# A change to a kernel

A Trainium2 kernel in Tile for eight cores. Each change is traced through the code before it is run; then its result is given, and at the end why.

## The inputs

From the reference program:

~~~python
kernel_name = 'mk_flamingo_gated_d1_seqx_r4_9298f4'
~~~

The reference program's inputs, by name, type and shape, before any split over the cores:

~~~text
x: bfloat16 [1, 2048, 256]
ctx_1024: bfloat16 [1, 1601, 256]
g_xattn: bfloat16 [1]
g_ffn: bfloat16 [1]
L0_xattn_Wq: bfloat16 [256, 256]
L0_xattn_bq: bfloat16 [256]
L0_xattn_Wk: bfloat16 [256, 256]
L0_xattn_bk: bfloat16 [256]
L0_xattn_Wv: bfloat16 [256, 256]
L0_xattn_bv: bfloat16 [256]
L0_xattn_Wo: bfloat16 [256, 256]
L0_xattn_bo: bfloat16 [256]
L0_ffn_router_weight: bfloat16 [8, 256]
L0_ffn_gate_up_proj: bfloat16 [8, 256, 256]
L0_ffn_down_proj: bfloat16 [8, 256, 128]
L0_ffn_shared_gate_w: bfloat16 [512, 256]
L0_ffn_shared_up_w: bfloat16 [512, 256]
L0_ffn_shared_down_w: bfloat16 [256, 512]
L0_ffn_shared_expert_gate_w: bfloat16 [1, 256]
~~~

## The kernel

This version passes the check below.

~~~python
import contextlib
import numpy as np
import concourse.bass as bass
import concourse.tile as tile
from concourse import mybir
from concourse.masks import make_identity
BF = mybir.dt.bfloat16
F32 = mybir.dt.float32
U32 = mybir.dt.uint32
ACT = mybir.ActivationFunctionType
ALU = mybir.AluOpType
ET = mybir.EngineType
NK = 1601
NKT = 13
H = 16
KCH = [(0, 256), (256, 768), (768, 1280), (1280, 1601)]
FILL0 = {
    1: [("k", 1, 0), ("k", 1, 1)],
    3: [("v", 0), ("v", 1)],
    5: [("k", 2, 0)],
    7: [("k", 2, 1), ("v", 2)],
    9: [("v", 3)],
    11: [("k", 3, 0), ("v", 4)],
    13: [("k", 3, 1)],
    15: [("v", 5), ("q0",)],
    17: [("v", 6), ("q1", 0)],
    19: [("q1", 1), ("late",)],
}
COLS = {"k": 1024, "v": 1024, "q0": 256, "q1": 256, "late": 32}
STEPS1 = {23: 1, 24: 1, 27: 1, 29: 2, 31: 2, 33: 2, 35: 1, 36: 1, 37: 1, 39: 2}
DEN_LO, DEN_HI = 1e-30, 1e30
WARM_HEAD = (5, 1, 2)
WARM_COLS = 1550
WARM_O = {20: 1, 22: 2, 23: 1, 25: 1, 26: 1, 41: 2}
WARM_END = 3
WARM_TAIL = (8, 2, 6, 4)
def input_shard_spec():
    return {"x": (None, ("core_a", "core_b", "hbm"), None)}
def kernel(tc, ins, outs):
    nc = tc.nc
    out = outs[0]
    x = ins["x"]
    ctx = ins["ctx_1024"]
    es = contextlib.ExitStack()
    with es:
        es.enter_context(tc.manual_schedule(engines={ET.Pool, ET.PE, ET.DVE, ET.Activation}))
        W = es.enter_context(tc.sbuf_pool(name="w", bufs=1))
        wk = es.enter_context(tc.sbuf_pool(name="wk", bufs=2))
        PP = es.enter_context(tc.sbuf_pool(name="pp", bufs=6))
        PO = es.enter_context(tc.psum_pool(name="po", bufs=2))
        ps_es = contextlib.ExitStack()
        PS = ps_es.enter_context(tc.psum_pool(name="ps", bufs=1))
        def wt(shape, dt, name):
            return W.tile(shape, dt, name=name)
        xs = wt([128, 2, 256], BF, "xs")
        nc.sync.dma_start(xs[:], x[0].rearrange("(t p) f -> p t f", p=128))
        wqk = wt([128, 2, 2, 256], BF, "wqk")
        nc.scalar.dma_start(wqk[:, 0], ins["L0_xattn_Wk"][:, :].rearrange("(a p) f -> p a f", p=128))
        nc.scalar.dma_start(wqk[:, 1], ins["L0_xattn_Wq"][:, :].rearrange("(a p) f -> p a f", p=128))
        WkT = wt([128, 2, 256], BF, "WkT")
        WqT = wt([128, 2, 256], BF, "WqT")
        WvT = wt([128, 2, 256], BF, "WvT")
        WoT = wt([128, 2, 272], BF, "WoT")
        ctxT = wt([128, 2, 1616], BF, "ctxT")
        WguT = wt([128, 2, 2048], BF, "WguT")
        WdT = wt([128, 1, 2048], BF, "WdT")
        WsgT = wt([128, 2, 512], BF, "WsgT")
        WsuT = wt([128, 2, 512], BF, "WsuT")
        WsdT = wt([128, 4, 256], BF, "WsdT")
        def tdma(dst, src):
            nc.sync.dma_start_transpose(dst, src)
        tdma(ctxT[:, :, 0:256], ctx[0, 0:256, :])
        tdma(ctxT[:, :, 256:768], ctx[0, 256:768, :])
        tdma(WvT[:], ins["L0_xattn_Wv"][:, :])
        tdma(ctxT[:, :, 768:1600], ctx[0, 768:1600, :])
        tdma(WoT[:, :, 0:256], ins["L0_xattn_Wo"][:, :])
        gu = ins["L0_ffn_gate_up_proj"][:, :, :].rearrange("e i h -> (e i) h")
        tdma(WsgT[:], ins["L0_ffn_shared_gate_w"][:, :])
        tdma(WsuT[:], ins["L0_ffn_shared_up_w"][:, :])
        tdma(WguT[:, :, 0:1024], gu[0:1024])
        tdma(WguT[:, :, 1024:2048], gu[1024:2048])
        tdma(WsdT[:], ins["L0_ffn_shared_down_w"][:, :])
        tdma(WdT[:], ins["L0_ffn_down_proj"][:, :, :].rearrange("e h i -> (e h) i"))
        zz = wt([128, 512], BF, "zz")
        nc.vector.memset(zz[:], 0.0)
        ones = wt([128, 1], BF, "ones")
        nc.vector.memset(ones[:], 1.0)
        nh = wt([128, 1], F32, "nh")
        nc.vector.memset(nh[:], -0.5)
        scr = wt([128, 2], F32, "scr")
        nc.scalar.activation(scr[:, 0:1], zz[:, 0:1], ACT.Exp)
        ident = wt([128, 128], BF, "ident")
        make_identity(nc, ident[:])
        iota = np.zeros((128, 20), np.float32)
        par = (np.arange(128) // 16) % 2
        iota[:, 0] = 0.25 * (par == 0)
        iota[:, 1] = 0.25 * (par == 1)
        iota[:, 2:10] = np.arange(8)[None, :]
        iota[:, 16:20] = np.arange(128)[:, None] // 32 == np.arange(4)[None, :]
        cst = wt([128, 20], F32, "cst")
        tab = nc.inline_tensor(iota)
        nc.gpsimd.dma_start(cst[:], tab[:])
        bcol = wt([128, 2, 2], BF, "bcol")
        nc.gpsimd.dma_start(bcol[:, 0, :], ins["L0_xattn_bk"][:].rearrange("(m p) -> p m", p=128))
        nc.gpsimd.dma_start(bcol[:, 1, :], ins["L0_xattn_bq"][:].rearrange("(m p) -> p m", p=128))
        gg = wt([128, 2], BF, "gg")
        nc.gpsimd.dma_start(gg[:, 0:1], ins["g_xattn"][:].partition_broadcast(128))
        def dummy(dst, n):
            nc.tensor.matmul(dst, zz[:, 0:128], zz[:, 0:n], start=True, stop=True)
        def rstd(dst, var):
            ve = wk.tile([128, 1], F32, name="ve")
            nc.vector.tensor_scalar(ve[:], var, 1e-5, None, ALU.add)
            nc.gpsimd.tensor_tensor(dst, ve[:], nh[:], ALU.pow)
        dS = PS.tile([128, 2, 512], F32, name="sB")
        for _ in range(WARM_HEAD[0]):
            dummy(dS[:, 0, :], 512)
        mv = wt([128, 2, 2], F32, "mv")
        rs = wt([128, 2], F32, "rs")
        for t in range(2):
            st = wk.tile([128, 6], F32, name="st")
            nc.vector.bn_stats(st[:], xs[:, t, :])
            nc.vector.bn_aggr(mv[:, t, :], st[:])
            rstd(rs[:, t:t + 1], mv[:, t, 1:2])
        def xnorm(t):
            xn = wk.tile([128, 256], BF, name="xn")
            nc.vector.tensor_scalar(xn[:], xs[:, t, :], mv[:, t, 0:1], rs[:, t:t + 1], ALU.subtract, ALU.mult)
            return xn
        for c in range(2):
            tp = PO.tile([128, 2, 128], BF, name="o")
            for a in range(2):
                nc.tensor.transpose(tp[:, a, :], wqk[:, 0, a, c * 128:(c + 1) * 128], ident[:])
            nc.scalar.copy(WkT[:, c, :].rearrange("p (a f) -> p a f", a=2), tp[:])
        bkq = wt([128, 2, 2], F32, "bkq")
        nc.gpsimd.tensor_copy(bkq[:], bcol[:])
        nc.gpsimd.dma_start(gg[:, 1:2], ins["g_ffn"][:].partition_broadcast(128))
        bvb = wt([128, 256], BF, "bvb")
        nc.gpsimd.dma_start(bvb[:], ins["L0_xattn_bv"][:].partition_broadcast(128))
        V = wt([128, NKT, H, 17], BF, "V")
        nc.gpsimd.memset(V[:, :, :, 16:17], 1.0)
        identf = wt([128, 128], F32, "identf")
        nc.gpsimd.tensor_copy(identf[:], ident[:])
        bob = wt([128, 256], BF, "bob")
        nc.gpsimd.dma_start(bob[:], ins["L0_xattn_bo"][:].partition_broadcast(128))
        wr = wt([16, 256], BF, "wr")
        nc.gpsimd.dma_start(wr[0:8, :], ins["L0_ffn_router_weight"][:, :])
        nc.gpsimd.dma_start(wr[8:9, :], ins["L0_ffn_shared_expert_gate_w"][:, :])
        nc.gpsimd.dma_start(
            ctxT[:, :, 1600:1601],
            ctx[0, 1600:1601, :].rearrange("o (c p) -> p c o", p=128),
        )
        KT = wt([128, 2, 1664], BF, "KT")
        tg = wt([128, 2], F32, "tg")
        bvt = wt([128, 256], F32, "bvt")
        def kproj_mm(ch, m, dst=None):
            k0, k1 = KCH[ch]
            kp = PO.tile([128, 512], F32, name="o") if dst is None else dst
            for c in range(2):
                nc.tensor.matmul(kp[:, 0:k1 - k0], WkT[:, c, m * 128:(m + 1) * 128], ctxT[:, c, k0:k1],
                                 start=(c == 0), stop=(c == 1))
            return kp
        def kproj_ev(kp, ch, m, eng="v"):
            k0, k1 = KCH[ch]
            if eng == "v":
                nc.vector.tensor_scalar(KT[:, m, k0:k1], kp[:, 0:k1 - k0], bkq[:, 0, m:m + 1], None, ALU.add)
            else:
                nc.scalar.activation(KT[:, m, k0:k1], kp[:, 0:k1 - k0], ACT.Identity, bias=bkq[:, 0, m:m + 1])
        def vproj(i):
            kts = [kt for kt in (2 * i, 2 * i + 1) if kt < NKT]
            n = min(128, NK - kts[0] * 128)
            w = len(kts)
            vp = PO.tile([128, 2, 256], F32, name="o")
            for a, kt in enumerate(kts):
                for c in range(2):
                    nc.tensor.matmul(vp[0:n, a, :], ctxT[:, c, kt * 128:kt * 128 + n], WvT[:, c, :],
                                     start=(c == 0), stop=(c == 1))
            nc.vector.scalar_tensor_tensor(
                V[0:n, kts[0]:kts[0] + w, :, 0:16],
                vp[0:n, 0:w, :].rearrange("p a (h d) -> p a h d", d=16), tg[0:n, 0:1],
                bvt[0:n, :].rearrange("p (h d) -> p h d", d=16).unsqueeze(1).to_broadcast([n, w, 16, 16]),
                ALU.mult, ALU.add)
        xnT = wt([128, 2, 256], BF, "xnT")
        Qb = wt([128, 2, 2, 256], BF, "Qb")
        def q_in(t, xn):
            tp = PO.tile([128, 2, 128], BF, name="o")
            for c in range(2):
                nc.tensor.transpose(tp[:, c, :], xn[:, c * 128:(c + 1) * 128], ident[:])
            nc.vector.tensor_copy(xnT[:, :, t * 128:(t + 1) * 128], tp[:])
        def q_mm(t, m):
            qp = PO.tile([128, 128], F32, name="o")
            for c in range(2):
                nc.tensor.matmul(qp[:], WqT[:, c, m * 128:(m + 1) * 128], xnT[:, c, t * 128:(t + 1) * 128],
                                 start=(c == 0), stop=(c == 1))
            return qp
        def q_ev(qp, t, m):
            ts = slice(t * 128, (t + 1) * 128)
            nc.vector.scalar_tensor_tensor(
                Qb[:, m, :, ts], qp[:].unsqueeze(1).to_broadcast([128, 2, 128]), bkq[:, 1, m:m + 1],
                cst[:, 0:2].unsqueeze(2).to_broadcast([128, 2, 128]), ALU.add, ALU.mult)
        for _ in range(WARM_HEAD[1]):
            dummy(dS[:, 0, :], 512)
        tq = PS.tile([128, 4, 128], BF, name="pv")
        for c in range(2):
            for a in range(2):
                nc.tensor.transpose(tq[:, 2 * c + a, :], wqk[:, 1, a, c * 128:(c + 1) * 128], ident[:])
        nc.scalar.copy(WqT[:].rearrange("p c (a f) -> p (c a) f", a=2), tq[:])
        q_in(0, xnorm(0))
        kk = PS.tile([128, 3, 512], F32, name="sA")
        for m in range(2):
            kproj_mm(0, m, kk[:, m, :])
        for m in range(2):
            kproj_ev(kk[:, m, :], 0, m, "s")
        for m in range(2):
            q_ev(q_mm(0, m), 0, m)
        for _ in range(WARM_HEAD[2]):
            dummy(dS[:, 0, :], 512)
        xn1 = xnorm(1)
        qg = wt([128, 2], F32, "qg")
        nc.scalar.activation(tg[:, 0:1], gg[:, 0:1], ACT.Tanh)
        def gates():
            nc.vector.tensor_scalar(bvt[:], bvb[:], tg[:, 0:1], None, ALU.mult)
            nc.scalar.activation(tg[:, 1:2], gg[:, 1:2], ACT.Tanh)
            for i, v in enumerate((0.25, 0.5)):
                nc.gpsimd.tensor_scalar(qg[:, i:i + 1], tg[:, 1:2], v, None, ALU.mult)
        xb = wt([128, 2, 256], F32, "xb")
        xbc = wt([128, 256], F32, "xbc")
        wos = wt([128, 2], F32, "wos")
        wrT = wt([128, 2, 9], F32, "wrT")
        def run_fill(u):
            if u[0] == "v":
                vproj(u[1])
            elif u[0] == "k":
                kproj_ev(kproj_mm(u[1], u[2]), u[1], u[2])
            elif u[0] == "q0":
                q_in(1, xn1)
            elif u[0] == "q1":
                q_ev(q_mm(1, u[1]), 1, u[1])
            else:
                for t in range(2):
                    nc.vector.scalar_tensor_tensor(xb[:, t, :], bob[:], tg[:, 0:1], xs[:, t, :], ALU.mult, ALU.add)
                st = wk.tile([128, 6], F32, name="st")
                nc.vector.bn_stats(st[:], xb[:, 1, :])
                mvb = wk.tile([128, 2], F32, name="mvb")
                nc.vector.bn_aggr(mvb[:], st[:])
                nc.vector.tensor_scalar(xbc[:], xb[:, 1, :], mvb[:, 0:1], None, ALU.subtract)
                nc.vector.reduce_sum(wos[:], WoT[:, :, 0:256], axis=mybir.AxisListType.X)
                nc.vector.tensor_scalar(WoT[:, :, 256:257], wos[:].unsqueeze(2), 1.0 / 256, None, ALU.mult)
                wp = PO.tile([128, 2, 16], BF, name="o")
                for c in range(2):
                    nc.tensor.transpose(wp[:, c, 0:9], wr[0:9, c * 128:(c + 1) * 128], ident[0:9, 0:9])
                nc.vector.tensor_copy(wrT[:], wp[:, :, 0:9])
        SZ = {"sA": 3, "sB": 2}
        def groups(tags, partial):
            full = [(kt, j) for kt in range(NKT - 1) for j in range(4)]
            part = [(NKT - 1, j) for j in range(4)]
            gs = []
            for k, tag in enumerate(tags):
                src, w = (part, 2) if k in partial else (full, SZ[tag])
                gs.append((tag, src[:w]))
                del src[:w]
            assert not full and not part
            return gs
        def emit_s(t, tag, g):
            n = min(128, NK - g[0][0] * 128)
            nb = len(g)
            S = PS.tile([128, SZ[tag], 512], F32, name=tag)
            for m in range(2):
                for b, (kt, j) in enumerate(g):
                    r = slice(32 * j, 32 * j + 32)
                    nc.tensor.matmul(
                        S[0:n, b, m * 256:(m + 1) * 256].rearrange("p (r q) -> p r q", r=2),
                        KT[r, m, kt * 128:kt * 128 + n],
                        Qb[r, m, :, t * 128:(t + 1) * 128], start=True, stop=True)
            P = PP.tile([128, 3, 512], BF, name="P")
            nc.scalar.activation(P[0:n, 0:nb, :], S[0:n, 0:nb, :], ACT.Exp)
            return P
        pvs = {}
        def emit_pv(t, g, P, first, last):
            if first:
                pvs[t] = PS.tile([128, 512], F32, name="pv")
            pv = pvs[t]
            k, tot = 0, 4 * len(g)
            for b, (kt, j) in enumerate(g):
                n = min(128, NK - kt * 128)
                for c4 in range(4):
                    h = (c4 // 2) * 8 + 2 * j + (c4 % 2)
                    nc.tensor.matmul(pv[:, h * 17:(h + 1) * 17], P[0:n, b, c4 * 128:(c4 + 1) * 128],
                                     V[0:n, kt, h, :], start=(first and k == 0),
                                     stop=(last and k == tot - 1), skip_group_check=True)
                    k += 1
        def warm_pv(t, k):
            for _ in range(k):
                nc.tensor.matmul(pvs[t][:, 272:512], zz[:, 0:128], zz[:, 0:240], start=False, stop=False,
                                 skip_group_check=True)
        mines = [wt([128, 256], BF, "mine0"), wt([128, 258], BF, "mine1")]
        cnt = wt([128, 2], F32, "cnt")
        def in_range(t, dn):
            ge = wk.tile([128, 16], F32, name="ge")
            nc.vector.tensor_scalar(ge[:], dn, DEN_LO, None, ALU.is_ge)
            ok = wk.tile([128, 16], F32, name="ok")
            nc.vector.scalar_tensor_tensor(ok[:], dn, DEN_HI, ge[:], ALU.is_le, ALU.mult)
            nc.vector.reduce_sum(cnt[:, t:t + 1], ok[:], axis=mybir.AxisListType.X)
            if t == 1:
                nc.vector.tensor_tensor(mines[1][:, 256:258], cnt[:, 0:1].to_broadcast([128, 2]),
                                        cnt[:, 1:2].to_broadcast([128, 2]), ALU.add)
        def ffn(pv, xbt, dst, tail, warm, t=None):
            sc = 1 if tail else 0
            pvv = pv[:, 0:272].rearrange("p (h e) -> p h e", e=17)
            den = wk.tile([128, 16], F32, name="den")
            rec = wk.tile([128, 16], F32, name="rec")
            nc.vector.reciprocal(rec[:], pvv[:, :, 16])
            att = wk.tile([128, 16, 16], F32, name="att")
            nc.vector.tensor_tensor(att[:], pvv[:, :, 0:16], rec[:].unsqueeze(2).to_broadcast([128, 16, 16]), ALU.mult)
            nc.vector.tensor_copy(den[:], pvv[:, :, 16])
            yield 0
            warm(0)
            af = att[:].rearrange("p h d -> p (h d)")
            tp = PO.tile([128, 2, 128], F32, name="o")
            for c in range(2):
                nc.tensor.transpose(tp[:, c, :], af[:, c * 128:(c + 1) * 128], identf[:])
            aH = wk.tile([128, 2, 128], BF, name="aH")
            aL = wk.tile([128, 2, 128], BF, name="aL")
            nc.vector.tensor_copy(aH[:], tp[:])
            nc.vector.tensor_tensor(aL[:], tp[:], aH[:], ALU.subtract)
            if t is not None:
                in_range(t, den[:])
            yield 256
            warm(1)
            wo = PO.tile([128, 256], F32, name="o")
            for k, a in enumerate((aH, aL)):
                for c in range(2):
                    nc.tensor.matmul(wo[:], a[:, c, :], WoT[:, c, 0:256], start=(k == 0 and c == 0),
                                     stop=(k == 1 and c == 1))
            x1 = wk.tile([128, 256], F32, name="x1")
            nc.vector.tensor_tensor(x1[:], wo[:], xbt, ALU.add)
            st = wk.tile([128, 6], F32, name="st")
            nc.vector.bn_stats(st[:], x1[:])
            mv2 = wk.tile([128, 2], F32, name="mv2")
            nc.vector.bn_aggr(mv2[:], st[:])
            rs2 = wk.tile([128, 1], F32, name="rs2")
            rstd(rs2[:], mv2[:, 1:2])
            xn2 = wk.tile([128, 256], BF, name="xn2")
            nc.vector.tensor_scalar(xn2[:], x1[:], mv2[:, 0:1], rs2[:], ALU.subtract, ALU.mult)
            xn2f = wk.tile([128, 256], F32, name="xn2f")
            nc.vector.tensor_scalar(xn2f[:], x1[:], mv2[:, 0:1], rs2[:], ALU.subtract, ALU.mult)
            yield 1024
            warm(2)
            tp2 = PO.tile([128, 2, 128], BF, name="o")
            for c in range(2):
                nc.tensor.transpose(tp2[:, c, :], xn2[:, c * 128:(c + 1) * 128], ident[:])
            xT = wk.tile([128, 2, 128], BF, name="xT")
            nc.vector.tensor_copy(xT[:], tp2[:])
            tp3 = PO.tile([128, 2, 128], F32, name="o")
            for c in range(2):
                nc.tensor.transpose(tp3[:, c, :], xn2f[:, c * 128:(c + 1) * 128], identf[:])
            xTf = wk.tile([128, 2, 128], F32, name="xTf")
            if tail:
                nc.scalar.copy(xTf[:], tp3[:])
            else:
                nc.vector.tensor_copy(xTf[:], tp3[:])
            yield 512
            actT = wk.tile([128, 12, 128], BF, name="actT")
            cwb = []
            wv = wk.tile([128, 1], F32, name="wv")
            x1s = wk.tile([128, 256], F32, name="x1s")
            lg = wk.tile([128, 2], F32, name="lg")
            mf = wk.tile([128, 2], F32, name="mf")
            th2 = wk.tile([128, 2], F32, name="th2")
            cwh = wk.tile([128, 8], BF, name="cwh")
            AB = wk.tile([128, 4, 8], F32, name="AB")
            def router_a():
                lp = PO.tile([128, 16], F32, name="o")
                for c in range(2):
                    nc.tensor.matmul(lp[:, 0:9], xTf[:, c, :], wrT[:, c, :], start=(c == 0), stop=(c == 1))
                mx = wk.tile([128, 8], F32, name="mx")
                mi = wk.tile([128, 8], U32, name="mi")
                nc.vector.max(mx[:], lp[:, 0:8])
                nc.vector.tensor_tensor(lg[:, 0:1], mx[:, 1:2], mx[:, 0:1], ALU.subtract)
                nc.vector.max_index(mi[:], mx[:], lp[:, 0:8])
                nc.vector.tensor_copy(lg[:, 1:2], lp[:, 8:9])
                nc.scalar.activation(th2[:], lg[:, 0:2], ACT.Tanh, scale=0.5)
                nc.vector.tensor_copy(mf[:], mi[:, 0:2])
                nc.vector.tensor_tensor(AB[:, 0:2, :], cst[:, 2:10].unsqueeze(1).to_broadcast([128, 2, 8]),
                                        mf[:].unsqueeze(2).to_broadcast([128, 2, 8]), ALU.is_equal)
                nc.vector.tensor_tensor(AB[:, 2, :], AB[:, 0, :], AB[:, 1, :], ALU.add)
                nc.vector.tensor_tensor(AB[:, 3, :], AB[:, 1, :], AB[:, 0, :], ALU.subtract)
            def router_b():
                nc.vector.scalar_tensor_tensor(cwh[:], AB[:, 3, :], th2[:, 0:1], AB[:, 2, :], ALU.mult, ALU.add)
                nc.vector.tensor_scalar(wv[:], th2[:, 1:2], 1.0, qg[:, sc:sc + 1], ALU.add, ALU.mult)
            def bcast(i):
                cb = PO.tile([128, 4, 128], F32, name="o")
                for k in range(4):
                    e = 4 * i + k
                    nc.tensor.matmul(cb[:, k, :], cwh[:, e:e + 1].to_broadcast([128, 128]), ident[:],
                                     start=True, stop=True)
                cwb.append(cb)
            def down(fs, ks, lo=0, hi=99):
                for n, k in enumerate(ks):
                    if not lo <= n < hi:
                        continue
                    rhs = WdT[:, 0, k * 256:(k + 1) * 256] if k < 8 else WsdT[:, k - 8, :]
                    nc.tensor.matmul(fs, actT[:, k, :], rhs, start=(n == 0), stop=(n == len(ks) - 1))
            if t is None:
                act = wk.tile([128, 12, 128], BF, name="act")
                def token_mm(w, o):
                    T = PO.tile([128, 512], F32, name="o")
                    for c in range(2):
                        nc.tensor.matmul(T[:], xT[:, c, :], w[:, c, o:o + 512], start=(c == 0), stop=(c == 1))
                    return T
                def glu(o, G, U, shp):
                    th = wk.tile([128, 512], BF, name="thx")
                    thv = th[:, 0:shp[0] * 128].rearrange("p (e f) -> p e f", f=128)
                    nc.scalar.activation(thv, G, ACT.Tanh, scale=0.5)
                    a = wk.tile([128, 4, 128], F32, name="a4")
                    nc.vector.scalar_tensor_tensor(a[:, 0:shp[0], :], thv, 1.0, G, ALU.add, ALU.mult)
                    nc.vector.tensor_tensor(o, a[:, 0:shp[0], :], U, ALU.mult)
                router_a()
                router_b()
                for p in range(4):
                    T = token_mm(WguT, p * 512)[:].rearrange("p (e g f) -> p e g f", e=2, g=2)
                    b2 = wk.tile([128, 2, 128], F32, name="b2")
                    glu(b2[:], T[:, :, 0, :], T[:, :, 1, :], (2,))
                    nc.vector.tensor_tensor(act[:, 2 * p:2 * p + 2, :], b2[:],
                                            cwh[:, 2 * p:2 * p + 2].unsqueeze(2).to_broadcast([128, 2, 128]), ALU.mult)
                G, U = token_mm(WsgT, 0), token_mm(WsuT, 0)
                glu(act[:, 8:12, :], G[:].rearrange("p (e f) -> p e f", f=128), U[:].rearrange("p (e f) -> p e f", f=128), (4,))
                for b in range(3):
                    T = PO.tile([128, 4, 128], BF, name="o")
                    for k in range(4):
                        nc.tensor.transpose(T[:, k, :], act[:, 4 * b + k, :], ident[:])
                    nc.vector.tensor_copy(actT[:, 4 * b:4 * b + 4, :], T[:])
                fs = PO.tile([128, 256], F32, name="o")
                down(fs[:], range(8, 12))
                nc.vector.scalar_tensor_tensor(x1s[:], fs[:], wv[:], x1[:], ALU.mult, ALU.add)
                fe = PO.tile([128, 256], F32, name="o")
                down(fe[:], range(8))
                nc.vector.scalar_tensor_tensor(dst, fe[:], qg[:, sc:sc + 1], x1s[:], ALU.mult, ALU.add)
            elif not tail:
                bx = wk.tile([128, 8, 128], F32, name="bx")
                def gu_unit(p):
                    T = PO.tile([128, 4, 128], F32, name="o")
                    if p < 4:
                        ws = [(WguT, (2 * p + i) * 256 + 128 * k) for k in range(2) for i in range(2)]
                    else:
                        ws = [(w, (p - 4) * 256 + 128 * i) for w in (WsgT, WsuT) for i in range(2)]
                    for s, (w, o) in enumerate(ws):
                        for c in range(2):
                            nc.tensor.matmul(T[:, s, :], w[:, c, o:o + 128], xT[:, c, :],
                                             start=(c == 0), stop=(c == 1))
                    a = wk.tile([128, 2, 128], F32, name="a")
                    th = wk.tile([128, 2, 128], BF, name="th")
                    nc.scalar.activation(th[:], T[:, 0:2, :], ACT.Tanh, scale=0.5)
                    nc.vector.scalar_tensor_tensor(a[:], th[:], 1.0, T[:, 0:2, :], ALU.add, ALU.mult)
                    o = actT[:, 2 * p:2 * p + 2, :] if p >= 4 else bx[:, 2 * p:2 * p + 2, :]
                    nc.vector.tensor_tensor(o, a[:], T[:, 2:4, :], ALU.mult)
                router_a()
                gu_unit(4)
                yield 1024
                router_b()
                gu_unit(5)
                yield 1024
                for p in range(4):
                    gu_unit(p)
                    yield 1024
                for i in range(2):
                    bcast(i)
                    nc.vector.tensor_tensor(actT[:, 4 * i:4 * i + 4, :], bx[:, 4 * i:4 * i + 4, :], cwb[i][:], ALU.mult)
                    yield 512
                fs = PO.tile([128, 256], F32, name="o")
                down(fs[:], range(8, 12))
                nc.vector.scalar_tensor_tensor(x1s[:], fs[:], wv[:], x1[:], ALU.mult, ALU.add)
                yield 1024
                fe = PO.tile([128, 256], F32, name="o")
                down(fe[:], range(8), 0, 4)
                yield 1024
                down(fe[:], range(8), 4, 8)
                nc.vector.scalar_tensor_tensor(dst, fe[:], qg[:, sc:sc + 1], x1s[:], ALU.mult, ALU.add)
        def tail_ffn(warm):
            pvv = pvs[1][:, 0:272].rearrange("p (h e) -> p h e", e=17)
            rec = wk.tile([128, 16], F32, name="rec")
            nc.vector.reciprocal(rec[:], pvv[:, :, 16])
            att = wk.tile([128, 16, 16], F32, name="att")
            for c in range(2):
                hs = slice(8 * c, 8 * c + 8)
                nc.vector.tensor_tensor(att[:, hs, :], pvv[:, hs, 0:16],
                                        rec[:, hs].unsqueeze(2).to_broadcast([128, 8, 16]), ALU.mult)
            den = wk.tile([128, 16], F32, name="den")
            nc.vector.tensor_copy(den[:], pvv[:, :, 16])
            yield
            warm(0)
            af = att[:].rearrange("p h d -> p (h d)")
            aH, aL, tps = [], [], []
            for c in range(2):
                tp = PO.tile([128, 128], F32, name="o")
                nc.tensor.transpose(tp[:], af[:, c * 128:(c + 1) * 128], identf[:])
                tps.append(tp)
                aH.append(wk.tile([128, 128], BF, name="aH%d" % c))
                aL.append(wk.tile([128, 128], BF, name="aL%d" % c))
            nc.vector.tensor_copy(aH[0][:], tps[0][:])
            nc.scalar.copy(aH[1][:], tps[1][:])
            for c in range(2):
                nc.vector.tensor_tensor(aL[c][:], tps[c][:], aH[c][:], ALU.subtract)
            warm(1)
            wo = PT.tile([128, 512], F32, name="g1")
            for k, (a, c) in enumerate(((aH, 0), (aL, 0), (aH, 1), (aL, 1))):
                nc.tensor.matmul(wo[:, 0:257], a[c][:], WoT[:, c, 0:257], start=(k == 0), stop=(k == 3))
            x1c = wk.tile([128, 256], F32, name="x1c")
            nc.vector.scalar_tensor_tensor(x1c[:], wo[:, 0:256], wo[:, 256:257], xbc[:], ALU.subtract, ALU.add)
            warm(2)
            xt = PT.tile([128, 2, 128], F32, name="u1")
            for c in range(2):
                nc.tensor.transpose(xt[:, c, :], x1c[:, c * 128:(c + 1) * 128], identf[:])
            st = wk.tile([128, 6], F32, name="st")
            nc.vector.bn_stats(st[:], x1c[:])
            mv2 = wk.tile([128, 2], F32, name="mv2")
            nc.vector.bn_aggr(mv2[:], st[:])
            rs2 = wk.tile([128, 1], F32, name="rs2")
            rstd(rs2[:], mv2[:, 1:2])
            xT = wk.tile([128, 2, 128], BF, name="xT")
            nc.scalar.copy(xT[:], xt[:])
            xTf = wk.tile([128, 2, 128], F32, name="xTf")
            nc.vector.tensor_copy(xTf[:], xt[:])
            warm(3)
            def token_mm(name, w, o):
                T = PT.tile([128, 512], F32, name=name)
                for c in range(2):
                    nc.tensor.matmul(T[:], xT[:, c, :], w[:, c, o:o + 512], start=(c == 0), stop=(c == 1))
                return T
            Gs = token_mm("g2", WsgT, 0)
            Us = token_mm("u2", WsuT, 0)
            lp = PO.tile([128, 16], F32, name="o")
            for c in range(2):
                nc.tensor.matmul(lp[:, 0:9], xTf[:, c, :], wrT[:, c, :], start=(c == 0), stop=(c == 1))
            Ts = [token_mm(("g0", "u0", "g1", "u1")[p], WguT, p * 512) for p in range(4)]
            x1 = wk.tile([128, 256], F32, name="x1")
            nc.vector.tensor_tensor(x1[:], wo[:, 0:256], xb[:, 1, :], ALU.add)
            in_range(1, den[:])
            mx = wk.tile([128, 8], F32, name="mx")
            mi = wk.tile([128, 8], U32, name="mi")
            lg = wk.tile([128, 2], F32, name="lg")
            mf = wk.tile([128, 2], F32, name="mf")
            th2 = wk.tile([128, 2], F32, name="th2")
            rsh = wk.tile([128, 1], F32, name="rsh")
            nc.gpsimd.tensor_scalar(rsh[:], rs2[:], 0.5, None, ALU.mult)
            nc.vector.max(mx[:], lp[:, 0:8])
            nc.vector.tensor_tensor(lg[:, 0:1], mx[:, 1:2], mx[:, 0:1], ALU.subtract)
            nc.vector.tensor_copy(lg[:, 1:2], lp[:, 8:9])
            nc.scalar.activation(th2[:], lg[:], ACT.Tanh, scale=rsh[:])
            nc.vector.max_index(mi[:], mx[:], lp[:, 0:8])
            nc.vector.tensor_copy(mf[:], mi[:, 0:2])
            AB = wk.tile([128, 4, 8], F32, name="AB")
            nc.vector.tensor_tensor(AB[:, 0:2, :], cst[:, 2:10].unsqueeze(1).to_broadcast([128, 2, 8]),
                                    mf[:].unsqueeze(2).to_broadcast([128, 2, 8]), ALU.is_equal)
            nc.vector.tensor_scalar(AB[:, 0:2, :], AB[:, 0:2, :], rs2[:], None, ALU.mult)
            nc.vector.tensor_tensor(AB[:, 2, :], AB[:, 0, :], AB[:, 1, :], ALU.add)
            nc.vector.tensor_tensor(AB[:, 3, :], AB[:, 1, :], AB[:, 0, :], ALU.subtract)
            cw = wk.tile([128, 9], F32, name="cw9")
            nc.vector.tensor_scalar(cw[:, 8:9], th2[:, 1:2], 1.0, rs2[:], ALU.add, ALU.mult)
            nc.vector.scalar_tensor_tensor(cw[:, 0:8], AB[:, 3, :], th2[:, 0:1], AB[:, 2, :], ALU.mult, ALU.add)
            act = wk.tile([128, 12, 128], BF, name="act")
            actT = wk.tile([128, 12, 128], BF, name="actT")
            a_s = wk.tile([128, 512], F32, name="a_s")
            nc.scalar.activation(a_s[:], Gs[:], ACT.Silu, scale=rs2[:])
            a_e = []
            for p in range(4):
                a = wk.tile([128, 2, 128], F32, name="a_e%d" % p)
                nc.scalar.activation(a[:], Ts[p][:].rearrange("p (e g f) -> p e g f", e=2, g=2)[:, :, 0, :], ACT.Silu,
                                     scale=rs2[:])
                a_e.append(a)
            nc.vector.scalar_tensor_tensor(act[:, 8:12, :].rearrange("p e f -> p (e f)"), Us[:], cw[:, 8:9], a_s[:],
                                           ALU.mult, ALU.mult)
            fe = PT.tile([128, 512], F32, name="g2")
            def flip(ks, eng):
                T = PO.tile([128, 4, 128], BF, name="o")
                for i, k in enumerate(ks):
                    nc.tensor.transpose(T[:, i, :], act[:, k, :], ident[:])
                n = len(ks)
                if eng == "v":
                    nc.vector.tensor_copy(actT[:, ks[0]:ks[0] + n, :], T[:, 0:n, :])
                else:
                    nc.scalar.copy(actT[:, ks[0]:ks[0] + n, :], T[:, 0:n, :])
            def down(ks, first, last):
                for k in ks:
                    rhs = WdT[:, 0, k * 256:(k + 1) * 256] if k < 8 else WsdT[:, k - 8, :]
                    nc.tensor.matmul(fe[:, 0:256], actT[:, k, :], rhs, start=(first and k == ks[0]),
                                     stop=(last and k == ks[-1]))
            def up(p):
                ac = wk.tile([128, 2, 128], F32, name="ac")
                nc.gpsimd.tensor_tensor(ac[:], a_e[p][:], cw[:, 2 * p:2 * p + 2].unsqueeze(2).to_broadcast([128, 2, 128]),
                                        ALU.mult)
                nc.vector.tensor_tensor(act[:, 2 * p:2 * p + 2, :],
                                        Ts[p][:].rearrange("p (e g f) -> p e g f", e=2, g=2)[:, :, 1, :], ac[:], ALU.mult)
            flip(range(8, 12), "s")
            up(0)
            up(1)
            flip(range(0, 4), "s")
            down(range(8, 12), True, False)
            up(2)
            flip(range(4, 6), "s")
            down(range(0, 4), False, False)
            up(3)
            flip(range(6, 8), "v")
            down(range(4, 6), False, False)
            down(range(6, 8), False, True)
            nc.vector.scalar_tensor_tensor(mines[1][:, 0:256], fe[:, 0:256], qg[:, 1:2], x1[:], ALU.mult, ALU.add)
        def send(t, src, dst, w):
            every = wt([128, 8, src.shape[1]], BF, "every%s" % t)
            with tc.collective(replica_groups=[list(range(8))], shared_outs=[every[:]], sems=1) as cc:
                (recv,) = cc.sems
                inc = cc.remote_dma_broadcast_einops(every[:], src[:], remote_sem=recv, repeat="R p f -> S p R f")
                cc.wait_inc(recv, inc, acquire=[every[:]])
            nc.sync.dma_start(dst, every[:, :, 0:w])
            return every
        orow = out[0].rearrange("(r t p) f -> t p r f", p=128, t=2)
        def attend_safe(qs, kx, vx):
            S = PX.tile([128, 2048], F32, name="sx")
            for k0 in range(0, NK, 512):
                k1 = min(k0 + 512, NK)
                nc.tensor.matmul(S[:, k0:k1], qs[:], kx[:, k0:k1], start=True, stop=True)
            nmx = wk.tile([128, 1], F32, name="nmx")
            nc.vector.reduce_max(nmx[:], S[:, 0:NK], axis=mybir.AxisListType.X, negate=True)
            Pq = wk.tile([128, 1664], BF, name="Pq")
            nc.scalar.activation(Pq[:, 0:NK], S[:, 0:NK], ACT.Exp, bias=nmx[:])
            Pk = wk.tile([128, NKT, 128], BF, name="Pk")
            for a, b in ((0, 8), (8, 12), (12, 13)):
                T = PX.tile([128, 8, 128], BF, name="tx")
                n = min(128, NK - a * 128)
                for kt in range(a, b):
                    nc.tensor.transpose(T[0:n, kt - a, :], Pq[:, kt * 128:kt * 128 + n], ident[:])
                nc.vector.tensor_copy(Pk[0:n, a:b, :], T[0:n, 0:b - a, :])
            pv = PX.tile([128, 17], F32, name="pvx")
            for kt in range(NKT):
                n = min(128, NK - kt * 128)
                nc.tensor.matmul(pv[:], Pk[0:n, kt, :], vx[0:n, kt, :], start=(kt == 0), stop=(kt == NKT - 1))
            return pv
        gs0 = groups(["sA", "sB"] * 10 + ["sA"], (19, 20))
        gs1 = groups(["sB", "sA"] * 10 + ["sB"], (18, 20))
        seq = [(0, tag, g) for tag, g in gs0] + [(1, tag, g) for tag, g in gs1]
        n0, n = len(gs0), len(seq)
        Ps = {}
        st8 = {"gen": None, "steps": 0, "pv": 0}
        def pv_step():
            i = st8["pv"]
            t, tag, g = seq[i]
            emit_pv(t, g, Ps[i], i in (0, n0), i in (n0 - 1, n - 1))
            st8["pv"] += 1
            if i == n0 - 1:
                st8["gen"] = ffn(pvs[0], xb[:, 0, :], mines[0][:], False, lambda k: None, 0)
                next(st8["gen"])
        def advance(k):
            cols = 0
            for _ in range(k):
                if st8["gen"] is None:
                    break
                try:
                    cols += next(st8["gen"])
                except StopIteration:
                    st8["gen"] = None
                    send(0, mines[0], orow[0], 256)
                    cols += 1024
            return cols
        for i, (t, tag, g) in enumerate(seq):
            Ps[i] = emit_s(t, tag, g)
            if i == 3:
                gates()
            cols = 0
            if (tag == "sB" and i >= 5) or i == n0 + 1:
                lim = i - 2
                if i == n0 + 2:
                    lim = -1
                while st8["pv"] <= lim:
                    pv_step()
            for u in FILL0.get(i, []):
                run_fill(u)
                k = COLS[u[0]]
                if u == ("v", 6):
                    k = 512
                elif u[0] == "k" and u[1] == 3:
                    k = 642
                cols += k
            cols += advance(STEPS1.get(i, 0))
            if i in WARM_O:
                wo = PO.tile([128, 512], F32, name="o")
                for _ in range(WARM_O[i]):
                    dummy(wo[:], 512)
                    cols += 512
            if tag == "sB" and 5 <= i and n0 not in (i - 1, i - 2, i - 4):
                warm_pv(seq[st8["pv"] - 1][0], min(2 if i == n0 else 9, -(-max(0, WARM_COLS - cols) // 240)))
        while st8["pv"] < n:
            if st8["pv"] == n - 1:
                wo = PO.tile([128, 512], F32, name="o")
                for _ in range(WARM_END):
                    dummy(wo[:, 0:256], 256)
            pv_step()
        nc.scalar.activation(scr[0:65, 1:2], Ps[n - 1][0:65, 0, 0:1], ACT.Silu)
        while st8["gen"] is not None:
            advance(1)
        warm_t = []
        def warm(k):
            if not warm_t:
                warm_t.append(PT.tile([128, 512], F32, name="u0"))
            for _ in range(WARM_TAIL[k]):
                dummy(warm_t[0][:, 0:128], 128)
        tail = tail_ffn(warm)
        next(tail)
        ps_es.close()
        pt_es = contextlib.ExitStack()
        PT = pt_es.enter_context(tc.psum_pool(name="pt", bufs=1, reuse_waits="tile"))
        for _ in tail:
            pass
        every1 = send(1, mines[1], orow[1], 256)
        fl = PT.tile([128, 512], F32, name="g2")
        nc.tensor.matmul(fl[0:1, 0:8], ones[:], every1[:, :, 256:257].rearrange("p r o -> p (r o)"), start=True, stop=True)
        tot = wt([1, 1], F32, "tot")
        nc.vector.reduce_sum(tot[:], fl[0:1, 0:8], axis=mybir.AxisListType.X)
        bad = wt([1, 1], mybir.dt.int32, "bad")
        nc.vector.tensor_scalar(bad[:], tot[:], float(8 * 256 * H), None, ALU.not_equal)
        pt_es.close()
        flag = nc.values_load(bad[0:1, 0:1], min_val=0, max_val=1)
        with tc.If(flag > 0, preferred_fallthrough_block=False):
            with tc.psum_pool(name="px", bufs=1) as PX:
                both = wt([128, 2, 256], BF, "both")
                acc = wt([128, 2, 2, 4, 2, 17], F32, "acc")
                Vv = V[:].rearrange("p k (m j r) e -> p k m j r e", m=2, r=2)
                with tc.For_i(0, 2) as m:
                    kx = wk.tile([128, 1664], BF, name="kx")
                    nc.vector.tensor_copy(kx[:, 0:NK], KT[:, bass.ds(m, 1), 0:NK].rearrange("p o k -> p (o k)"))
                    with tc.For_i(0, 2) as r:
                        with tc.For_i(0, 4) as j:
                            hm = wk.tile([128, 1], F32, name="hm")
                            nc.vector.tensor_copy(hm[:], cst[:, bass.ds(j + 16, 1)])
                            vx = wk.tile([128, NKT, 17], BF, name="vx")
                            for n, a, b in ((128, 0, 12), (NK - 1536, 12, 13)):
                                nc.vector.tensor_copy(
                                    vx[0:n, a:b, :],
                                    Vv[0:n, a:b, bass.ds(m, 1), bass.ds(j, 1), bass.ds(r, 1), :]
                                    .rearrange("p k o w u e -> p k (o w u e)"))
                            with tc.For_i(0, 2) as t:
                                qs = wk.tile([128, 128], BF, name="qs")
                                nc.vector.tensor_scalar(
                                    qs[:], Qb[:, bass.ds(m, 1), bass.ds(r, 1), bass.ds(t * 128, 128)]
                                    .rearrange("p o u q -> p (o u q)"), hm[:], None, ALU.mult)
                                pvx = attend_safe(qs, kx, vx)
                                nc.vector.tensor_copy(
                                    acc[:, bass.ds(t, 1), bass.ds(m, 1), bass.ds(j, 1), bass.ds(r, 1), :]
                                    .rearrange("p o u j w e -> p (o u j w e)"), pvx[:])
                with tc.For_i(0, 2) as t:
                    at = wk.tile([128, 272], F32, name="at")
                    nc.vector.tensor_copy(at[:], acc[:, bass.ds(t, 1)].rearrange("p o m j r e -> p (o m j r e)"))
                    xbt = wk.tile([128, 256], F32, name="xbt")
                    nc.vector.tensor_copy(xbt[:], xb[:, bass.ds(t, 1), :].rearrange("p o f -> p (o f)"))
                    mt = wk.tile([128, 256], BF, name="mt")
                    for _ in ffn(at, xbt[:], mt[:], False, lambda k: None):
                        pass
                    nc.vector.tensor_copy(both[:, bass.ds(t, 1), :].rearrange("p o f -> p (o f)"), mt[:])
                send(2, both[:].rearrange("p t f -> p (t f)"), out[0].rearrange("(r t p) f -> p r t f", p=128, t=2), 512)
~~~

## The check

Each version is built for the chip and then run in the instruction-level simulator with its race detector on. The run must end, and the outputs must be finite and agree with the reference within bounds. A version can fail by a data race, a semaphore race, a deadlock, NaN or inf, wrong values, a read of memory that it has not written, or a refusal by the build. The simulator fills memory that was never written with NaN and refuses most reads of bytes that still belong to an earlier tile. Tile gives a tile its slot at its first write; tiles of one tag take their slots in the order in which the code first writes them, while other ready work may be reordered; a deadlock over slots is found when the kernel is built. The race detector takes semaphore waits and drains, with what follows from them, as order. Queue order serves between TensorE's matmuls and transposes, except in the row-tile case below; on another engine it does not order a compute instruction's write after an earlier compute instruction's read, whatever the distance. It also counts as data races, when nothing orders them, two engines on one PSUM bank and 32-partition quadrant, reads included; two matmuls from different row tiles of one tiling mode into one bank and quadrant; and two Pool instructions in which different Q7 cores both read or both write the same 16 partitions, the cores being counted from each operand's start partition. A wait on an engine's compute instruction covers its earlier compute instructions. Most reads of SBUF or PSUM bytes last written under another tensor's name are refused, padding included.

## Change 1, to the kernel above

~~~diff
--- before.py
+++ after.py
@@ -29,6 +29,7 @@
 COLS = {"k": 1024, "v": 1024, "q0": 256, "q1": 256, "late": 32}
 STEPS1 = {23: 1, 24: 1, 27: 1, 29: 2, 31: 2, 33: 2, 35: 1, 36: 1, 37: 1, 39: 2}
 DEN_LO, DEN_HI = 1e-30, 1e30
+SPLIT = 4
 WARM_HEAD = (5, 1, 2)
 WARM_COLS = 1550
 WARM_O = {20: 1, 22: 2, 23: 1, 25: 1, 26: 1, 41: 2}
@@ -602,14 +603,20 @@
             down(range(4, 6), False, False)
             down(range(6, 8), False, True)
             nc.vector.scalar_tensor_tensor(mines[1][:, 0:256], fe[:, 0:256], qg[:, 1:2], x1[:], ALU.mult, ALU.add)
-        def send(t, src, dst, w):
-            every = wt([128, 8, src.shape[1]], BF, "every%s" % t)
-            with tc.collective(replica_groups=[list(range(8))], shared_outs=[every[:]], sems=1) as cc:
-                (recv,) = cc.sems
-                inc = cc.remote_dma_broadcast_einops(every[:], src[:], remote_sem=recv, repeat="R p f -> S p R f")
-                cc.wait_inc(recv, inc, acquire=[every[:]])
-            nc.sync.dma_start(dst, every[:, :, 0:w])
-            return every
+        def send(t, src, dst, w, parts=1):
+            f = src.shape[1]
+            q = 128 // parts
+            rows = [slice(i * q, i * q + q) for i in range(parts)]
+            got = [wt([128, 8, f], BF, "every%s_%d" % (t, i)) for i in range(parts)]
+            with tc.collective(replica_groups=[list(range(8))], shared_outs=[g[r] for g, r in zip(got, rows)],
+                               sems=parts) as cc:
+                incs = [cc.remote_dma_broadcast_einops(g[r], src[r], remote_sem=sem, repeat="R p f -> S p R f")
+                        for g, r, sem in zip(got, rows, cc.sems)]
+                for g, r, sem, inc in zip(got, rows, cc.sems, incs):
+                    cc.wait_inc(sem, inc, acquire=[g[r]])
+            for g, r in zip(got, rows):
+                nc.sync.dma_start(dst[r], g[r, :, 0:w])
+            return zip(got, rows)
         orow = out[0].rearrange("(r t p) f -> t p r f", p=128, t=2)
         def attend_safe(qs, kx, vx):
             S = PX.tile([128, 2048], F32, name="sx")
@@ -707,9 +714,11 @@
         PT = pt_es.enter_context(tc.psum_pool(name="pt", bufs=1, reuse_waits="tile"))
         for _ in tail:
             pass
-        every1 = send(1, mines[1], orow[1], 256)
+        every1 = send(1, mines[1], orow[1], 256, SPLIT)
         fl = PT.tile([128, 512], F32, name="g2")
-        nc.tensor.matmul(fl[0:1, 0:8], ones[:], every1[:, :, 256:257].rearrange("p r o -> p (r o)"), start=True, stop=True)
+        for g, r in every1:
+            nc.tensor.matmul(fl[0:1, 0:8], ones[r], g[r, :, 256:257].rearrange("p r o -> p (r o)"),
+                             start=(r.start == 0), stop=(r.stop == 128))
         tot = wt([1, 1], F32, "tot")
         nc.vector.reduce_sum(tot[:], fl[0:1, 0:8], axis=mybir.AxisListType.X)
         bad = wt([1, 1], mybir.dt.int32, "bad")
~~~

### Trace

1. The diff, hunk by hunk.
   - `SPLIT = 4` is a new constant.
   - `send` gains `parts=1`. It now makes `parts` SBUF tiles `every{t}_{i}` of [128, 8, f], slices partitions by `rows`, takes `sems=parts`, issues one broadcast and one `wait_inc` per part, and issues one output DMA per part. It returns `zip(got, rows)`.
   - `send(1, ...)` passes `SPLIT`. The count matmul into `fl[0:1, 0:8]` (pool `pt`, tag `g2`, one PSUM bank) becomes a loop over the parts, accumulating.

2. Slices. With `parts=4`, `q = 32`, so the rows are 0:32, 32:64, 64:96 and 96:128. For t=0 and t=2, `parts=1`, `q = 128` and the row slice is 0:128. `mines[1]` is [128, 258], so `f = 258`. `dst[r]` is [32, 8, 256] and `g[r, :, 0:w]` is [32, 8, 256]. These agree. For t=2, `f = 512`, and `dst[0:128]` leaves the former whole pattern unchanged.

3. Does SBUF still hold everything? One part tile takes 8*258*2 = 4128 bytes per partition, and every partition reserves it whatever rows are used. Three more tiles add 12384 bytes. The `w` pool was about 77 KB (V 7072, KT 6656, ctxT 6464, WguT 8192, the others smaller, `every2` 8192) and becomes about 90 KB. `pp` is 6*3072 = 18432. One slot set of `wk` is about 47 KB, led by bx 4096, the `a_e` tiles 4096, Pq, Pk and kx at about 3328 each, and act and actT at 3072 each. Two sets make about 94 KB. The total is near 202000 bytes against about 212992 usable, a margin of roughly 10 KB. Space closes.

4. Who writes the bytes that are read? Part i is written only on `g[r]`, and the other 96 partitions of that tile stay unwritten. The readers are `g[r, :, 0:w]` and `g[r, :, 256:257]`, both on the same 32 partitions. The broadcast fills all eight peers' slots along dimension 1, as the single broadcast did. Column 256 of `mines[1]` comes from `in_range(1, ...)`, which writes 256:258 inside the tail. No unwritten byte is read.

5. Can one part's arrivals satisfy another part's wait? `zip(got, rows, cc.sems)` pairs part 0 with sem 0 and so on up to part 3 with sem 3, and both the sending list and the waiting loop use the same pairing. Each `wait_inc` uses the `inc` returned for its own broadcast. Four separate counts rule out cross-filling. All four sends are issued before the first wait, so no core holds back a peer's data while waiting.

6. Is the returned `zip` exhausted early? The DMA loop in `send` builds its own `zip`; the returned one is fresh and is consumed once by the matmul loop. The result of send 0 is ignored. Closed.

7. The matmul loop by hand.
   - Trip 0: `ones[0:32]` and `g[0:32, :, 256:257]`, K=32, M=1, N=8, start=True, stop=False.
   - Trip 1: partitions 32:64, start=False.
   - Trip 2: partitions 64:96, start=False.
   - Trip 3: partitions 96:128, start=False, stop=True.
   
   The operands are bf16 in SBUF, both start on the same quadrant, and the output is PSUM fp32. All are legal. In program order the arithmetic is right: the first clears the bits and overwrites, and the rest add, giving the same sum over 128 partitions.

8. Which part of the array does each trip use? The Trainium skill's TensorE page says the row tile follows from where the operands start in SBUF. The trips therefore sit on row tiles 0, 32, 64 and 96, each 32 rows high, in one tiling mode. The output starts at PSUM partition 0 every time, so the column tile is the same. All four write `fl[0:1, 0:8]`: one bank, quadrant 0, the same eight words.

9. Does anything order trip 1 after trip 0 has finished? Between the two calls the Python code only advances the loop. Trip 1 needs `g` part 1, whose arrival hangs on remote semaphore 1, and that says nothing of trip 0's matmul on PE. All waits of the collective also stand before the first matmul. No other engine reads `fl` until `reduce_sum`, after trip 3, so no round trip through another engine separates the trips. Tile gives two TensorE instructions queue order only, and the check excludes queue order across row tiles. The Trainium skill's PSUM page warns that two TensorE writes from different row tiles of one tiling mode into one bank and quadrant raise a collision at four or more fp32 columns. Here there are eight.

10. Does the older code contain the same shape harmlessly? `emit_s` uses rows `32 * j`, but each b has its own bank `S[0:n, b, ...]`. Group (12,0),(12,1) puts j=0 in bank 0 and j=1 in bank 1, and the two m passes into one bank share the same j. A later group in that slot waits for the Exp that read the earlier one. The old count matmul used all 128 rows in a single instruction. Only the new loop sends different row tiles to one bank with no wait between them.

11. `fl` takes tag `g2` after `fe`. The last reader of `fe` writes `mines[1]`, which the sends need, so the slot is free before trip 0. `reduce_sum` reads after the last matmul under a Tile wait. Neither place adds a fault.

12. Weighing: space, semaphore pairing, written bytes and the sum's value close. The four matmuls from row tiles 0, 32, 64 and 96 into quadrant 0 of one bank are unordered by any wait on every schedule. The forecast is a data race reported on `fl`. A builder refusal of partition-sliced shared outputs remains a small possibility, with no printed line to support it.

Verdict before the run: it fails with a data race (chance of passing: 6 in 100).

### Result

The version failed with a data race.

~~~text
concourse.bass_interp.WorkerRaceCondition: Worker process crashed during simulation: 1 (exit code 1), 3 (exit code 1), 4 (exit code 1), 7 (exit code 1), 8 (exit code 1)
Worker 1 raised bass_rust.PsumBankConflict: PSUM bank conflict (core 0): PE WRITE(g2_1535) and the earlier PE WRITE(g2_1535) both use PSUM bank 5, partitions 0-31, and nothing orders them: the earlier instruction is PE instruction #1776 and engine PE is only synchronized with PE instructions through #1774. PSUM collision: two Tensor Engine matmuls from different row tiles (stationary operands at SBUF partitions 0 and 32, tiling mode 32x32) write the same PSUM bank quadrant (partitions 0-0 and 0-0) without ordering. The PE array runs different row tiles of one tiling mode concurrently; on trn2  [cut]
Prior Instruction I-1536 :  PE Matmult wait:S[DVE_88]>=116 out=[dt.float32@g2_1535_set:[[512, 1], [1, 8]]] in=[dt.bfloat16@every1_0_1517_set+256:[[2064, 32], [258, 8]], dt.bfloat16@ones_139_set:[[1, 32], [1, 1]]] start_tensor_calc=True stop_tensor_calc=False tile_size=(32, 32) tile_position=(0, 0) ldweights=False  update:S[PE_88]++1 layer=timed_kernel
Current Instruction I-1537 :  PE Matmult wait:S[DMAHOSTGEN0_88]>=32 out=[dt.float32@g2_1535_set:[[512, 1], [1, 8]]] in=[dt.bfloat16@every1_1_1518_set+66304:[[2064, 32], [258, 8]], dt.bfloat16@ones_139_set+32:[[1, 32], [1, 1]]] start_tensor_calc=False stop_tensor_calc=False tile_size=(32, 32) tile_position=(32, 0) ldweights=False  update:S[PE_88]++1 layer=timed_kernel
Prior Instruction Traceback:
File "kernel.py", line 720, in kernel
nc.tensor.matmul(fl[0:1, 0:8], ones[r], g[r, :, 256:257].rearrange("p r o -> p (r o)"),
~~~

## Trying a fix

Steps 8 and 9 found it: g2_1535 is `fl`, I-1536 and I-1537 are trips 0 and 1, at tile positions (0, 0) and (32, 0) in bank 5. Gathering the four counts into one SBUF tile leaves a single 128-row matmul, as before the change.

~~~diff
--- before.py
+++ after.py
@@ -717,7 +717,8 @@
         every1 = send(1, mines[1], orow[1], 256, SPLIT)
         fl = PT.tile([128, 512], F32, name="g2")
+        cs = wt([128, 8], BF, "cs")
         for g, r in every1:
-            nc.tensor.matmul(fl[0:1, 0:8], ones[r], g[r, :, 256:257].rearrange("p r o -> p (r o)"),
-                             start=(r.start == 0), stop=(r.stop == 128))
+            nc.vector.tensor_copy(cs[r], g[r, :, 256:257].rearrange("p r o -> p (r o)"))
+        nc.tensor.matmul(fl[0:1, 0:8], ones[:], cs[:], start=True, stop=True)
         tot = wt([1, 1], F32, "tot")
         nc.vector.reduce_sum(tot[:], fl[0:1, 0:8], axis=mybir.AxisListType.X)
~~~

One matmul writes `fl`, so no second row tile exists. The four copies fill disjoint 32-partition slices of `cs`, together all 128 rows, and the counts of 32 stay exact in bf16. Tile makes each copy wait for its part and the matmul for all copies. The new tile costs at most 128 bytes per partition beside a margin near 10 KB. The remaining risk is a fault of the four-part collective that the early stop hid. Chance of passing: 87 in 100.

The patched version passed the check.

The run confirms that the four row tiles were the only fault the check had to report; the patched version was not run on a chip. The patch cures it: `fl` gets one full-height matmul, and the four-part sends, waits and output DMAs all stay. It gives up the count matmul's start on early parts, since it waits for all four copies, though each copy can follow its own part. A PSUM tile per part was another place to mend.

## Why change 1 failed

The rule is the Trainium skill's, on its PSUM page: different row tiles of one tiling mode may run concurrently, and software must order them within one bank and quadrant. Before the change a single instruction over all 128 rows wrote the counts, so there was no second row tile to order.

A chip is exposed too: the page measured the collision error at four or more fp32 columns, and here there are eight. This kernel on a chip was not run.

The trace in hindsight. The forecast was right, and steps 8 and 9 decided it.

Step 9 is false in one clause: "All waits of the collective also stand before the first matmul." `cc.wait_inc` executes nothing by default; later accesses to that part's `acquire` buffer wait. The message shows at least one wait behind the first matmul: the second matmul itself carries `wait:S[DMAHOSTGEN0_88]>=32`. The finding survives, since a wait for arriving data orders nothing after the first matmul.

Step 3's tile sizes recount correctly: 4128 bytes a tile, 12384 added.

The result settles step 12's doubt: the build accepted the partition-sliced shared outputs, and the simulator reached the matmuls. The patched version passed with those outputs unchanged, so the early stop had hidden no second fault in them that the check reports.

To carry over. When one matmul over 128 partitions is split by partition slices into an accumulation on one PSUM tile, derive each trip's row tile from its operands' start partition. Queue order does not separate writes from different row tiles of one tiling mode into one bank and quadrant, and a wait for input data does not by itself either.
